# A change to a kernel

A Trainium2 kernel in raw Bass. Each change is traced through the code before it is run; then its result is given, and at the end why.

## The inputs

From the reference program:

~~~python
kernel_name = 'mk_sandwich_d1_jaxref_r4_401f01'
_drawn_inputs = setup_inputs
def setup_inputs(seed: int=0):
    np.random.seed(seed)
    _w = jnp.asarray
    def _L0_attn_setup():
        import jax, jax.numpy as jnp
        import numpy as np
        EMBED_DIM = 256
        NUM_HEADS = 16
        HEAD_DIM = EMBED_DIM // NUM_HEADS
        BATCH = 2
        SEQ = 512
        key = jax.random.key(seed)
        ks = jax.random.split(key, 9)
        f16 = jnp.float16
        def w(k):
            return (jax.random.normal(k, (EMBED_DIM, EMBED_DIM), dtype=jnp.float32) * 0.02).astype(f16)
        def b(k):
            return (jax.random.normal(k, (EMBED_DIM,), dtype=jnp.float32) * 0.02).astype(f16)
        hidden = (jax.random.normal(ks[0], (BATCH, SEQ, EMBED_DIM), dtype=jnp.float32) * 0.5).astype(f16)
        return {'hidden_states': hidden, 'wq': w(ks[1]), 'bq': b(ks[2]), 'wk': w(ks[3]), 'bk': b(ks[4]), 'wv': w(ks[5]), 'bv': b(ks[6]), 'wo': w(ks[7]), 'bo': b(ks[8])}
    _L0_attn_in = _L0_attn_setup()
    def _L0_ffn_setup():
        import jax, jax.numpy as jnp
        import numpy as np
        D, F, E, K = (256, 688, 8, 2)
        key = jax.random.key(seed)
        k0, k1, k2, k3, k4 = jax.random.split(key, 5)
        s = 0.02
        x = jax.random.normal(k0, (2, 128, D), jnp.float32)
        Ws = jax.random.normal(k1, (D, E), jnp.float32) * s
        bs = jnp.zeros((E,), jnp.float32)
        Wg = jax.random.normal(k2, (E, D, F), jnp.float32) * s
        Wu = jax.random.normal(k3, (E, D, F), jnp.float32) * s
        Wd = jax.random.normal(k4, (E, F, D), jnp.float32) * s
        return {'x': x, 'Ws': Ws, 'bs': bs, 'Wg': Wg, 'Wu': Wu, 'Wd': Wd}
    _L0_ffn_in = _L0_ffn_setup()
    _d = {'L0_attn_hidden_states': _L0_attn_in['hidden_states'], 'L0_attn_wq': _L0_attn_in['wq'], 'L0_attn_bq': _L0_attn_in['bq'], 'L0_attn_wk': _L0_attn_in['wk'], 'L0_attn_bk': _L0_attn_in['bk'], 'L0_attn_wv': _L0_attn_in['wv'], 'L0_attn_bv': _L0_attn_in['bv'], 'L0_attn_wo': _L0_attn_in['wo'], 'L0_attn_bo': _L0_attn_in['bo'], 'L0_ffn_Ws': _L0_ffn_in['Ws'], 'L0_ffn_bs': _L0_ffn_in['bs'], 'L0_ffn_Wg': _L0_ffn_in['Wg'], 'L0_ffn_Wu': _L0_ffn_in['Wu'], 'L0_ffn_Wd': _L0_ffn_in['Wd']}
    _x0 = _d['L0_attn_hidden_states']
    _d['L0_attn_hidden_states'] = jax.random.normal(jax.random.fold_in(jax.random.key(seed), 1), (8, 512, 256), dtype=_x0.dtype)
    del _x0
    return _d
def setup_inputs(seed=0):
    import zlib
    import numpy as np
    out = dict(_drawn_inputs(seed))
    spreads = {'L0_ffn_bs': (0.0, 0.1)}
    factors = {}
    for name, (base, spread) in spreads.items():
        noise = np.random.default_rng([zlib.crc32(name.encode()), seed]).standard_normal(out[name].shape)
        drawn = base * np.exp(spread * noise) if base else spread * noise
        out[name] = jnp.asarray(drawn.astype(out[name].dtype))
    for name, factor in factors.items():
        out[name] = (out[name] * factor).astype(out[name].dtype)
    return out
~~~

## The kernel

This version passes the check below. Parts that the changes do not touch are left out, as marked.

~~~python
from contextlib import ExitStack
import concourse.bass as bass
from concourse import mybir
ALU = mybir.AluOpType
ACT = mybir.ActivationFunctionType
AX = mybir.AxisListType
F32 = mybir.dt.float32
F16 = mybir.dt.float16
BF16 = mybir.dt.bfloat16
U32 = mybir.dt.uint32
P = 128
B, T, D = 8, 512, 256
H, HD = 16, 16
KD = D // P
QT = T // P
G, J = 4, 4
NT = B * QT
E, F = 8, 688
FC = -(-F // P)
# ... lines 20 to 26 stand in the diff
    return sum(T - P * kt for kt in key_tiles)
P_COL = {(kt, j): sum(width(tiles) for _, tiles in FILLS[:i]) + width(tiles[:m])
         for i, (j, tiles) in enumerate(FILLS) for m, kt in enumerate(tiles)}
P_COLS = sum(width(tiles) for _, tiles in FILLS)
TOP = 2
TS = 2 * P
REGION = B * T + TS
TILES = (TOP * B * T + E * (TS - 1)) // TS
SPARE_TILES = TILES - TOP * B * T // TS
ROWS = E * REGION + (SPARE_TILES + 1) * TS
RESULTS = TOP * B * T + (E + SPARE_TILES + 1) * TS
W = D + 4
GU_UP = (FC - 1) * P
GU_LAST = 2 * GU_UP
GU = GU_LAST + P // 2 + FR
PV_LAG = 7
LN_EPS = 1e-5
LN_EPS16 = 2.0 ** -24 * 168
WSCALE = 256.0
HSCALE = 64.0
MASK = -10000.0
INV_SCALE = float(HD) ** 0.5
def hold(eng, sem, value, spare):
    eng.wait_ge(sem, value)
    eng.sem_inc(spare, 1)
class Chain:
    def __init__(self, eng, sem, spare):
        self.eng, self.sem, self.spare, self.base, self.n = eng, sem, spare, 0, 0
    def link(self, ins):
        ins.then_inc(self.sem, 1)
        self.n += 1
        hold(self.eng, self.sem, self.base + self.n, self.spare)
    def mark(self, ins):
        ins.then_inc(self.sem, 1)
        self.n += 1
    def settle(self):
        hold(self.eng, self.sem, self.base + self.n, self.spare)
    def rebase(self, base):
        self.base, self.n = base, 0
def build(nc, x, wq, wk, wv, wo, bq, bk, bv, bo, ws, bs, wg, wu, wd, out):
    x1_dram = nc.dram_tensor("x1_rows", [NT * P, D], F16).ap()
    xs_dram = nc.dram_tensor("dispatch_rows", [ROWS, W // 2], F32).ap()
    ys_dram = nc.dram_tensor("expert_rows", [RESULTS, D], F32).ap()
    outer = ExitStack()
    with outer:
        def sb(stack, name, shape, dt):
            return stack.enter_context(nc.sbuf_tensor(name, shape, dt))
        def sem(name):
            return outer.enter_context(nc.semaphore(name))
        spare = sem("spare")
        bank = [outer.enter_context(nc.psum_tensor(f"bank{i}", [P, 512], F32)) for i in range(8)]
        keep = {
            "ident": sb(outer, "ident", [P, P], F16),
            "gu": [sb(outer, f"gu_part{i}", [P, E * KD * GU], F16) for i in range(2)],
            "wd": [sb(outer, f"wd_part{i}", [P, E * FC * D], F16) for i in range(2)],
            "slot": sb(outer, "slot", [P, QT, TOP], U32),
            "rows": sb(outer, "rows", [P, QT, TOP, W // 2], F32),
            "scattered": sem("scattered"),
            "fill": sb(outer, "fill", [P, E], F32),
            "first": sb(outer, "first", [P, E], F32),
# ... lines 87 to 94 stand in the diff
    for i in range(part * n // parts, (part + 1) * n // parts):
        t, r = i // TOP, i % TOP
        gp.indirect_dma_start(
            out=xs_dram[:, :], in_=keep["rows"][:, t, r, :], in_offset=None,
            out_offset=bass.IndirectOffsetOnAxis(ap=keep["slot"][:, t, r:r + 1], axis=0),
        ).then_inc(keep["scattered"], 16)
def attention(nc, sb, sem, spare, bank, keep, x, wq, wk, wv, wo, bq, bk, bv, bo, ws, bs, wg, wu, wd,
              x1_dram, xs_dram):
    x_v = x.rearrange("b (t p) d -> b p t d", p=P)
    x1_v = x1_dram.rearrange("(b t p) d -> b p t d", t=QT, p=P)
    ident = keep["ident"]
    stack = ExitStack()
    with stack:
        wq_sb = sb(stack, "wq_sb", [P, KD, G, P], F16)
        wk_sb = sb(stack, "wk_sb", [P, KD, G, P], F16)
        wv_sb = sb(stack, "wv_sb", [P, KD, D], F16)
        wo_sb = sb(stack, "wo_sb", [P, KD, D], F16)
        bq16 = sb(stack, "bq16", [P, G], F16)
        bk16 = sb(stack, "bk16", [P, G], F16)
        bq_sb = sb(stack, "bq_sb", [P, G], F32)
        bk_sb = sb(stack, "bk_sb", [P, G], F32)
        bv_sb = sb(stack, "bv_sb", [P, D], F16)
        bo_sb = sb(stack, "bo_sb", [P, D], F16)
        ws_f = sb(stack, "ws_f", [P, KD, E], F32)
        ws_r = sb(stack, "ws_r", [P, KD, E], F32)
        ws_part = sb(stack, "ws_part", [P, KD, 3, E], BF16)
        bs_sb = sb(stack, "bs_sb", [P, E], F32)
        mask = sb(stack, "mask", [P, T], F16)
        before = sb(stack, "before", [P, P], F16)
        ones = sb(stack, "ones", [P, P], F16)
        power = sb(stack, "power", [P, 2, QT], F32)
        wscale = sb(stack, "wscale", [P, 1], F32)
        iota8 = sb(stack, "iota8", [P, E], F32)
        x_sb = sb(stack, "x_sb", [P, QT, D], F16)
        xr_sb = sb(stack, "xr_sb", [P, QT, D], F16)
        xn = sb(stack, "xn", [P, QT, D], F16)
        xnT = sb(stack, "xnT", [P, KD, T], F16)
        qT = sb(stack, "qT", [P, G, T], F16)
        kT = sb(stack, "kT", [P, G, T], F16)
        va = sb(stack, "va", [P, G, QT, J, HD + 1], F16)
        v16 = sb(stack, "v16", [P, QT, J * HD], F16)
        nmax = sb(stack, "nmax", [P, 2, QT, P], F16)
        pT = sb(stack, "pT", [P, P_COLS], F16)
        unused = sb(stack, "unused", [P, 2, T], F16)
        rden = sb(stack, "rden", [P, QT, J], F32)
        att = sb(stack, "att", [P, QT, D], F16)
        attT = sb(stack, "attT", [P, KD, T], F16)
        y = sb(stack, "y", [P, QT, D], F16)
        x1 = sb(stack, "x1", [P, QT, D], F16)
        stats = sb(stack, "stats", [P, QT, 6], F32)
        mv = sb(stack, "mv", [P, QT, 2], F16)
        veps = sb(stack, "veps", [P, QT], F16)
        std = sb(stack, "std", [P, QT], F16)
        cen = sb(stack, "cen", [P, QT, D], F16)
        rstd = sb(stack, "rstd", [P, QT], F32)
        st_gu = sb(stack, "st_gu", [P, KD * F], F32)
        st_d = sb(stack, "st_d", [P, FC * D], F32)
        logit = sb(stack, "logit", [P, QT, E], F32)
        top = sb(stack, "top", [P, QT, E], F32)
# ... lines 154 to 164 left out
        rows16 = keep["rows"][:, :, :, :].bitcast(F16)
        slot, xn2 = keep["slot"], rows16[:, :, 0, 0:D]
        ids = sb(stack, "ids", [P, QT, TOP], F32)
        spare_ids = sb(stack, "spare_ids", [P, SPARE_TILES + 1, TS // P], F32)
        S_BANK, ST_BANK = (bank[0], bank[1]), (bank[2], bank[3])
        PV_BANK, Q_BANK, K_BANK, M_BANK = bank[4], bank[5], bank[6], bank[7]
        M16 = M_BANK[:, :].bitcast(F16)
        spares = pT[:, 0:(SPARE_TILES + 1) * (TS // P) * W].rearrange("p (e t w) -> p e t w", t=TS // P, w=W)
        OUT = PV_BANK[:, :].rearrange("p (t j c) -> p t j c", t=QT, j=J)
# ... lines 174 to 245 left out
        def places(b, which, part):
            if which == 1:
                return ((keep["wd"][part][:, bass.ds(b * (FC * D), FC * D)], st_d[:, :]),)
            dst = keep["gu"][part][:, bass.ds(b * (KD * GU), KD * GU)].rearrange("p (k c) -> p k c", k=KD)
# ... lines 250 to 254 left out
        with nc.Block() as block:
            @block.sync
            def _(sp):
# ... lines 258 to 266 left out
                def batch(b, first, in_last, more_x):
                    hold(sp, lo_ready, 3 * b + 1, spare)
                    load_gu(wu, b, u_in)
                    if not first:
                        hold(sp, x1_ready, b, spare)
                        sp.dma_start(x1_v[b - 1, :, :, :], x1[:, :, :]).then_inc(x1_out, 16)
                    load_x(xr_sb, b, xr_in)
                    if not in_last:
                        hold(sp, xn_ready, b + 2, spare)
                        if more_x:
                            load_x(x_sb, b + 2, x_in)
                        hold(sp, lo_ready, 3 * b + 2, spare)
                        load_d(b + 1)
                        hold(sp, lo_ready, 3 * b + 3, spare)
# ... lines 281 to 296 left out
                sp.dma_start(xs_dram[E * REGION:, :].rearrange("(e p t) w -> p e (t w)", p=P, t=TS // P),
# ... lines 298 to 304 left out
                sp.dma_start(x1_v[B - 1, :, :, :], x1[:, :, :]).then_inc(x1_out, 16)
# ... lines 306 to 308 left out
            def _(pool):
                gp = nc.gpsimd
                ch = Chain(pool, pool_const, spare)
                ch.link(gp.memset(power[:, 0, :], 0.5))
                ch.link(gp.memset(power[:, 1, :], -1.0))
                ch.link(gp.memset(wscale[:, :], WSCALE))
                ch.link(gp.memset(ones[:, :], 1.0))
                any_f = dict(allow_small_or_imprecise_dtypes=True)
                ch.link(gp.iota(spare_ids[:, :, :], [[TS, SPARE_TILES + 1], [1, TS // P]],
                                base=TOP * B * T + E * TS, channel_multiplier=TS // P, **any_f))
                ch.link(gp.iota(ids[:, :, :], [[TOP * P, QT], [1, TOP]], base=0, channel_multiplier=TOP, **any_f))
                pool.sem_inc(ids_ready, 1)
                ch.link(gp.iota(iota8[:, :], [[1, E]], base=0, channel_multiplier=0,
                                allow_small_or_imprecise_dtypes=True))
                ch.link(gp.iota(keep["fill"][:, :], [[REGION, E]], base=0, channel_multiplier=0,
                                allow_small_or_imprecise_dtypes=True))
                ch.link(gp.iota(keep["first"][:, :], [[REGION, E]], base=0, channel_multiplier=0,
                                allow_small_or_imprecise_dtypes=True))
                for part in keep["gu"]:
                    ch.link(gp.memset(part[:, :].rearrange("p (r c) -> p r c", c=GU)[:, :, GU_LAST + FR:GU_LAST + P // 2],
                                      0.0))
                ch.link(gp.memset(ident[:, :], 0.0))
                ch.link(gp.affine_select(out=ident[:, :], in_=ident[:, :], compare_op=ALU.not_equal, fill=1.0,
                                         base=0, pattern=[[-1, P]], channel_multiplier=1))
                ch.link(gp.memset(before[:, :], 0.0))
                ch.link(gp.affine_select(out=before[:, :], in_=before[:, :], compare_op=ALU.is_ge, fill=1.0,
                                         base=0, pattern=[[-1, P]], channel_multiplier=1))
                ch.link(gp.memset(mask[:, :], 0.0))
                diagonal = mask[:, T - P:T]
                ch.link(gp.affine_select(out=diagonal, in_=diagonal, compare_op=ALU.is_ge,
                                         fill=MASK * INV_SCALE, base=0, pattern=[[-1, P]], channel_multiplier=1))
                for g in range(G):
                    last = gp.memset(va[:, g, :, :, HD:HD + 1], 1.0)
# ... lines 342 to 344 left out
                def rsqrt(n):
                    hold(pool, var_ready, n + 1, spare)
                    gp.tensor_scalar(veps[:, :], mv[:, :, 1], LN_EPS16, None, ALU.add).then_inc(veps_ready, 1)
                    pool.wait_ge(veps_ready, n + 1)
                    gp.tensor_tensor(std[:, :], veps[:, :], power[:, 0, :], ALU.pow).then_inc(std_ready, 1)
                    pool.wait_ge(std_ready, n + 1)
                    gp.tensor_tensor(rstd[:, :], std[:, :], power[:, 1, :], ALU.pow).then_inc(rstd_ready, 1)
                def scale_stage(b, which):
                    stage, n, count = (st_gu, st_d, st_gu)[which], (KD * F, FC * D, KD * F)[which], 3 * b + which
                    pool.wait_ge(hi_ready, count + 1)
                    gp.tensor_tensor(stage[:, :], stage[:, :], wscale[:, 0:1].broadcast_to([P, n]),
                                     ALU.mult).then_inc(mul_ready, 1)
                def rest(b, which):
                    hold(pool, mul_ready, 3 * b + which + 1, spare)
                    for (dst, src), (high, _) in zip(places(b, which, 1), places(b, which, 0)):
                        last = gp.tensor_tensor(dst, src, high, ALU.subtract)
                    last.then_inc(lo_ready, 1)
                def cut(grp, c):
                    hold(pool, p_ready, NF * grp + J * (c + 1) + 2, spare)
                    tiles = TILES_OF[c]
                    at = P_COL[tiles[0], 0]
                    banks = pT[:, at:at + J * width(tiles)].rearrange("p (j n) -> p j n", j=J)
                    for kt in tiles:
                        at = P_COL[kt, 0] - P_COL[tiles[0], 0]
                        diagonal = banks[:, :, at:at + P]
                        last = gp.affine_select(out=diagonal, in_=diagonal, compare_op=ALU.is_ge, fill=0.0, base=0,
                                                pattern=[[0, J], [1, P]], channel_multiplier=-1)
                    last.then_inc(cut_ready, 1)
                def batch(b, first, in_last, scattering):
                    for g in range(G):
                        for c in range(CUTS):
# ... lines 376 to 383 left out
                            if at == (1, 0) and scattering:
                                hold(pool, slot_ready, b - 1, spare)
                                hold(pool, copy_ready, b - 1, spare)
                            if at in AT_SCATTER and scattering:
                                scatter_rows(gp, keep, xs_dram, AT_SCATTER.index(at), len(AT_SCATTER))
                            if at == (1, 2) and not first:
                                rsqrt(3 * b - (1 if in_last else 0))
                            if at == (2, 0):
                                if scattering:
                                    pool.wait_ge(keep["scattered"], 16 * TOP * QT * (b - 1))
# ... lines 394 to 410 left out
                hold(pool, slot_ready, B - 1, spare)
                hold(pool, copy_ready, B - 1, spare)
                scatter_rows(gp, keep, xs_dram, 0, 1)
                rsqrt(3 * B - 2)
                pool.wait_ge(keep["scattered"], 16 * TOP * QT * (B - 1))
# ... lines 416 to 418 left out
            def _(act):
# ... lines 420 to 455 left out
                def batch(b, first, in_last):
                    for g in range(G):
                        grp = G * b + g
                        for i, (j, tiles) in enumerate(FILLS):
                            lo, hi = P_COL[tiles[0], j], P_COL[tiles[0], j] + width(tiles)
# ... lines 461 to 498 left out
            def _(dve):
                v = nc.vector
                ch = Chain(dve, dve_chain, spare)
                wch = Chain(dve, ws_chain, spare)
# ... lines 503 to 534 left out
                def take_v(grp, g):
                    dve.wait_ge(v_mm, grp + 1)
                    v.tensor_copy(v16[:, :, :], M_BANK[:, 0:QT * J * HD].rearrange("p (t c) -> p t c", t=QT)
                                  ).then_inc(v16_ready, 1)
                    dve.wait_ge(v16_ready, grp + 1)
                    for t in range(QT):
                        last = v.tensor_tensor(va[:, g, t, :, 0:HD],
                                               v16[:, t, :].rearrange("p (j d) -> p j d", j=J),
                                               bv_sb[:, 64 * g:64 * (g + 1)].rearrange("p (j d) -> p j d", j=J), ALU.add)
                    last.then_inc(v_out, 1)
                def maxima(grp, g, i):
                    j, tiles = S_FILLS[i]
                    at = 0
                    hold(dve, s_mm, NF * grp + i + 1, spare)
                    for qt in tiles:
                        n = P * (qt + 1)
                        last = v.tensor_tensor_reduce(
                            out=unused[:, i % 2, at:at + n], in0=S_BANK[i % 2][:, at:at + n], in1=mask[:, T - n:T],
                            scale=-1.0, scalar=3.0e38, op0=ALU.add, op1=ALU.min,
# ... lines 554 to 556 left out
                def take_att(grp, g):
                    dve.wait_ge(pv_mm, NF * (grp + 2))
                    o = PV_BANK[:, :].rearrange("p (t j c) -> p t j c", t=QT, j=J)
                    ch.link(v.reciprocal(rden[:, :, :], o[:, :, :, HD]))
                    for t in range(QT):
                        last = v.tensor_tensor(att[:, t, 64 * g:64 * (g + 1)].rearrange("p (j d) -> p j d", j=J),
                                               o[:, t, :, 0:HD],
                                               rden[:, t, :].unsqueeze(2).broadcast_to([P, J, HD]), ALU.mult)
# ... lines 565 to 570 left out
                def bias_y(b):
                    dve.wait_ge(y_out, 2 * b + 2)
                    for t in range(QT):
                        last = v.tensor_tensor(y[:, t, :], y[:, t, :], bo_sb[:, :], ALU.add)
                    last.then_inc(y16_ready, 1)
                def add_x(b):
# ... lines 577 to 579 left out
                    v.tensor_tensor(x1[:, :, :], xr_sb[:, :, :], y[:, :, :], ALU.add).then_inc(x1_ready, 1)
                def finish(b, n, at):
# ... lines 582 to 599 left out
                    elif at in (11, 12):
                        if at == 11:
                            dve.wait_ge(x1_ready, b + 1)
                        norm_stats(x1, at - 11)
                    elif at == 13:
                        norm_moments(n + 1)
                    elif at in (14, 15):
                        norm_centre(x1, n + 1, at - 14)
# ... lines 608 to 613 left out
                def route(b, at):
                    if at == 0:
                        dve.wait_ge(logit_mm, b + 1)
                        v.tensor_tensor(logit[:, :, :], LOGITS, bs_sb[:, :].unsqueeze(1).broadcast_to([P, QT, E]),
                                        ALU.add).then_inc(logit_out, 1)
                    elif at == 1:
                        hold(dve, logit_out, b + 1, spare)
# ... lines 621 to 638 left out
                    elif at == 5:
                        ch.settle()
                        v.tensor_tensor(both[:, :, :], pick[0][:, :, :], pick[1][:, :, :], ALU.add
                                        ).then_inc(both_ready, 1)
                def slots(b, at):
                    if at == 0:
                        dve.wait_ge(rank_mm, b + 1)
                        ch.mark(v.tensor_tensor(row[:, :, :], RANKS,
                                                keep["fill"][:, :].unsqueeze(1).broadcast_to([P, QT, E]), ALU.add))
                        dve.wait_ge(e1_ready, b + 1)
                        ch.mark(v.tensor_scalar(den[:, :], e1[:, :], 1.0, None, ALU.add))
                    elif at == 1:
                        ch.settle()
                        v.tensor_tensor(keep["fill"][:, :], keep["fill"][:, :], TOTAL, ALU.add).then_inc(rank_out, 1)
# ... lines 653 to 662 left out
                    elif at == 3:
                        ch.settle()
                        v.tensor_copy(slot[:, :, :], slotf[:, :, :])
                        v.tensor_copy(keep["rows"][:, :, :, :].bitcast(U32)[:, :, :, D // 2], ids[:, :, :])
                        v.tensor_copy(keep["rows"][:, :, :, D // 2 + 1], wts[:, :, :]
                                      ).then_inc(slot_ready, 1)
                        ch.mark(v.tensor_scalar(ids[:, :, :], ids[:, :, :], float(TOP * T), None, ALU.add))
# ... lines 670 to 745 left out
            def _(pe):
# ... lines 747 to 767 left out
                def scores_qk(g, i):
                    (j, tiles), at = S_FILLS[i], 0
                    for qt in tiles:
# ... lines 771 to 775 left out
                def scores_kq(g, i):
                    (j, tiles), at = FILLS[i], 0
                    for kt in tiles:
# ... lines 779 to 789 left out
                def values(grp, g, i):
                    j, tiles = FILLS[i]
                    if j == 0:
                        pe.wait_ge(cut_ready, CUTS * grp + i // J + 1)
                    for kt in tiles:
# ... lines 795 to 874 left out
                            if g == 0:
                                pe.wait_ge(xnT_ready, b + 2)
                            pe.wait_ge(q_out, q_uses(grp, False) + 1)
                            project_q(g)
                            pe.wait_ge(k_out, grp + 4)
                            if g == 1 and not first:
                                pe.wait_ge(y_out, 2 * b)
                            if g == 3 and not first:
                                pe.wait_ge(rank_out, b)
                            project_k(g)
                        for i in range(NF - PV_LAG, NF):
                            values(grp, g, i)
                        if not in_last:
                            if g > 0:
                                pe.wait_ge(v_out, grp + 4)
                            if g == 1 and not first:
                                pe.wait_ge(attT_out, b)
                            if g == 3 and not first:
                                pe.wait_ge(xn2T_out, b)
                            project_v(g)
                pe.wait_ge(const_ready, 1)
                pe.wait_ge(xn_ready, 1)
                transpose4(xn, xnT_mm)
                pe.wait_ge(w_in, 16 * 10)
                pe.wait_ge(xnT_ready, 1)
                def first_projections(g, use):
                    if use:
                        pe.wait_ge(q_out, use)
                    project_q(g)
                    if g:
                        pe.wait_ge(k_out, g)
                    project_k(g)
                    if g:
                        pe.wait_ge(v_out, g)
                    project_v(g)
                def first_scores(grp):
                    pe.wait_ge(k_out, grp + 1)
                    for i in range(NF):
                        n = NF * grp + i
                        if n >= 2:
                            pe.wait_ge(s_max, n - 1)
                        scores_qk(grp, i)
                for g in range(G - 1):
                    first_projections(g, g)
                pe.wait_ge(q_out, G - 1)
                first_scores(0)
                pe.wait_ge(s_max, NF)
                add_maxima(0)
                first_projections(G - 1, G)
                first_scores(1)
                batch(0, True, False)
                with pe.Fori(1, B - 1) as b:
                    batch(b, False, False)
                batch(B - 1, False, True)
                pe.wait_ge(att_out, G * B)
                transpose4(att, attT_mm)
                project_out(B - 1)
                pe.wait_ge(xn2_ready, B)
                transpose4(xn2, xn2T_mm)
# ... lines 934 to 940 stand in the diff
    TAIL = [(i // 2, i % 2) for i in range(2 * PAIRS, NTILE)]
    TT = TS // P
    CP = FC // 2
    M_MAX = B * T // TS
    ident, gu_part, wd_part = keep["ident"], keep["gu"], keep["wd"]
    stack = ExitStack()
    with stack:
        iota_m = sb(stack, "iota_m", [P, M_MAX], F32)
        iota_i = sb(stack, "iota_i", [P, NTILE], F32)
        one8 = sb(stack, "one8", [P, E], F32)
        pads = sb(stack, "pads", [P, E, TT, W // 2], F32)
        pad_ids = sb(stack, "pad_ids", [P, E, TT], F32)
        fill_u = sb(stack, "fill_u", [P, E], U32)
        count = sb(stack, "count", [P, E], F32)
        over = sb(stack, "over", [P, E, M_MAX], F32)
        tiles = sb(stack, "tiles", [P, E], F32)
        cum = sb(stack, "cum", [P, E], F32)
        past = sb(stack, "past", [P, NTILE, E], F32)
        pastn = sb(stack, "pastn", [P, NTILE, E], F32)
        own = sb(stack, "own", [P, NTILE], F32)
        begun = sb(stack, "begun", [P, NTILE], F32)
        rowf = sb(stack, "rowf", [P, NTILE], F32)
        ownc = sb(stack, "ownc", [P, NTILE], F32)
        table = sb(stack, "table", [P, 2, NTILE], U32)
        xin = [sb(stack, f"xin{j}", [P, TT, W // 2], F32) for j in range(2)]
        xin16 = [x[:, :, :].bitcast(F16) for x in xin]
        dest = [sb(stack, f"dest{j}", [P, TT], U32) for j in range(2)]
        share = [sb(stack, f"share{j}", [P, TT], F32) for j in range(2)]
        xT = [sb(stack, f"xT{j}", [P, KD, TS], F16) for j in range(2)]
        act_g = sb(stack, "act_g", [P, CP, 2 * TS], F32)
        hid = sb(stack, "hid", [P, CP, 2 * TS], F32)
        h1 = sb(stack, "h1", [P, CP, 2 * TS], F16)
        h2 = sb(stack, "h2", [P, CP, 2 * TS], F16)
        y_sb = [sb(stack, f"y_sb{j}", [P, TT, D], F32) for j in range(2)]
        G_BANK, U_BANK, Y_BANK = bank[0:3], bank[3:6], bank[6:8]
        XT16 = G_BANK[0][:, 0:KD * TS // 2].bitcast(F16)
        consts = sem("consts")
        plan = sem("plan")
        table_ready = sem("table_ready")
        pad_ready = sem("pad_ready")
        padded = sem("padded")
        xin_in = [sem(f"xin_in{j}") for j in range(2)]
        xT_mm = sem("xT_mm")
        xT_ready = sem("xT_ready")
        up_mm = sem("up_mm")
        silu_ready = sem("silu_ready")
        hid_ready = sem("hid_ready")
        h1_ready = sem("h1_ready")
        h2_ready = sem("h2_ready")
        down_mm = sem("down_mm")
        y_ready = sem("y_ready")
        taken = sem("taken")
        ys_out = [sem(f"ys_out{j}") for j in range(2)]
        def block_of(n):
            if n < CP - 1:
                return slice(0, P), n, slice(0, 2 * TS), G_BANK[n][:, :], U_BANK[n][:, :]
            c = CP - 1
            if n == c:
                return slice(0, P), c, slice(0, TS), G_BANK[c][:, 0:TS], G_BANK[c][:, TS:2 * TS]
            both = U_BANK[c][:, 0:TS]
            return slice(0, FR), c, slice(TS, 2 * TS), both[0:FR, :], both[P // 2:P // 2 + FR, :]
        NB = CP + 1
        def rows_of(dram, row):
            return dram[bass.ds(row, TS), :].rearrange("(t p) d -> p t d", p=P)
        with nc.Block() as block:
            @block.sync
            def _(sp):
                def load(h, j):
                    row = sp.value_load(table[0:1, 0, bass.ds(2 * h + j, 1)], min_val=0, max_val=ROWS - TS)
                    sp.dma_start(xin[j][:, :, :], rows_of(xs_dram, row)).then_inc(xin_in[j], 16)
                sp.wait_ge(pad_ready, 1)
                for e in range(E):
                    row = sp.value_load(fill_u[0:1, e:e + 1], min_val=0, max_val=ROWS - TS)
                    sp.dma_start(xs_dram[bass.ds(row, TS), :].rearrange("(p t) w -> p (t w)", p=P),
                                 pads[:, e, :, :].rearrange("p t w -> p (t w)")).then_inc(padded, 16)
                sp.wait_ge(table_ready, 1)
                sp.wait_ge(padded, 16 * E)
                sp.wait_ge(keep["scattered"], 16 * TOP * QT * B)
                for j in range(2):
                    load(0, j)
                def reload(h, j):
                    hold(sp, xT_mm, 2 * h + j + 1, spare)
                    hold(sp, taken, 2 * h + j + 1, spare)
                    load(h + 1, j)
                with sp.Fori(0, (NTILE - 2) // 2) as h:
                    for j in range(2):
                        reload(h, j)
                for i in range((NTILE - 2) // 2 * 2, NTILE - 2):
                    reload(i // 2, i % 2)
            @block.gpsimd
            def _(pool):
                gp = nc.gpsimd
                any_f = dict(allow_small_or_imprecise_dtypes=True)
                gp.iota(iota_m[:, :], [[TS, M_MAX]], base=0, channel_multiplier=0, **any_f).then_inc(consts, 1)
                gp.iota(iota_i[:, :], [[1, NTILE]], base=0, channel_multiplier=0, **any_f).then_inc(consts, 1)
                gp.memset(one8[:, :], 1.0).then_inc(consts, 1)
                gp.iota(pad_ids[:, :, :], [[TS, E], [1, TT]], base=TOP * B * T, channel_multiplier=TT, **any_f
                        ).then_inc(consts, 1)
                scatter_rows(gp, keep, xs_dram, 0, 1)
                def store(h, j):
                    hold(pool, y_ready, 2 * h + j + 2, spare)
                    for t in range(TT):
                        gp.indirect_dma_start(
                            out=ys_dram[:, :], in_=y_sb[j][:, t, :], in_offset=None,
                            out_offset=bass.IndirectOffsetOnAxis(ap=dest[j][:, t:t + 1], axis=0),
                        ).then_inc(ys_out[j], 16)
                with pool.Fori(0, PAIRS) as h:
                    for j in range(2):
                        store(h, j)
                for h, j in TAIL:
                    store(h, j)
                for j in range(2):
                    pool.wait_ge(ys_out[j], 16 * TT * ((NTILE - j + 1) // 2))
            @block.scalar
            def _(act):
                sc = nc.scalar
                def take_xT(i, j):
                    act.wait_ge(xT_mm, i + 1)
                    sc.activation(xT[j][:, :, :], XT16.rearrange("p (k t) -> p k t", k=KD), ACT.Copy
                                  ).then_inc(xT_ready, 1)
                def tile(i, j, is_last):
                    def silu(n):
                        rows, c, cols, gate, _ = block_of(n)
                        act.wait_ge(up_mm, NB * i + n + 1)
                        sc.activation(act_g[rows, c, cols], gate, ACT.Silu, scale=1.0 / WSCALE
                                      ).then_inc(silu_ready, 1)
                    def high(n):
                        rows, c, cols, _, _ = block_of(n)
                        act.wait_ge(hid_ready, NB * i + n + 1)
                        act.wait_ge(down_mm, i + 1)
                        sc.activation(h1[rows, c, cols], hid[rows, c, cols], ACT.Copy).then_inc(h1_ready, 1)
                    for n in range(NB - 2):
                        silu(n)
                        high(n)
                    silu(NB - 2)
                    silu(NB - 1)
                    high(NB - 2)
                    high(NB - 1)
                    if not is_last:
                        take_xT(i + 1, 1 - j)
                take_xT(0, 0)
                with act.Fori(0, PAIRS) as h:
                    for j in range(2):
# ... lines 1084 to 1087 left out
            def _(dve):
                v = nc.vector
                dve.sem_inc(y_ready, 1)
                ch = Chain(dve, plan, spare)
                v.tensor_copy(fill_u[:, :], keep["fill"][:, :])
# ... lines 1093 to 1095 left out
                ch.link(v.tensor_tensor(count[:, :], keep["fill"][:, :], keep["first"][:, :], ALU.subtract))
                ch.link(v.tensor_tensor(over[:, :, :], count[:, :].unsqueeze(2).broadcast_to([P, E, M_MAX]),
                                        iota_m[:, :].unsqueeze(1).broadcast_to([P, E, M_MAX]), ALU.is_gt))
                ch.link(v.reduce_sum(tiles[:, :], over[:, :, :], AX.X))
                ch.link(v.tensor_tensor_scan(cum[:, :], one8[:, :], tiles[:, :], 0.0, ALU.mult, ALU.add))
                ch.link(v.tensor_tensor(past[:, :, :], iota_i[:, :].unsqueeze(2).broadcast_to([P, NTILE, E]),
                                        cum[:, :].unsqueeze(1).broadcast_to([P, NTILE, E]), ALU.is_ge))
                v.tensor_tensor(pastn[:, :, :], past[:, :, :], tiles[:, :].unsqueeze(1).broadcast_to([P, NTILE, E]),
# ... lines 1104 to 1108 left out
                ch.link(v.scalar_tensor_tensor(rowf[:, :], own[:, :], float(REGION), rowf[:, :], ALU.mult, ALU.add))
# ... lines 1110 to 1112 left out
                def tile(h, j, first):
                    i = 2 * h + j
                    dve.wait_ge(xin_in[j], 16 * h + 16)
                    if not first:
                        dve.wait_ge(ys_out[j], 16 * TT * h)
# ... lines 1118 to 1138 left out
                    for t in range(TT):
# ... lines 1140 to 1150 left out
            def _(pe):
                mm = nc.tensor.matmul
                def transpose_rows(h, j):
                    pe.wait_ge(xin_in[j], 16 * h + 16)
                    for k in range(KD):
                        for t in range(TT):
# ... lines 1157 to 1159 left out
                def up(i, j, c, col):
                    last = None
                    for half in range(2):
                        n, cols = 2 * c + half, slice(TS * half, TS * (half + 1))
                        if half and c == CP - 1:
                            last.then_inc(up_mm, 1)
                        if n < FC - 2:
                            sources = ((G_BANK[c][:, cols], n * P, P), (U_BANK[c][:, cols], GU_UP + n * P, P))
                        elif n == FC - 2:
                            sources = ((G_BANK[c][:, 0:TS], n * P, P), (G_BANK[c][:, TS:2 * TS], GU_UP + n * P, P))
                        else:
                            sources = ((U_BANK[c][:, 0:TS], GU_LAST, GU - GU_LAST),)
                        for dst, at, width in sources:
                            for s in range(2 * KD):
                                k, part = s // 2, s % 2
                                last = mm(dst[0:width, :], gu_part[part][:, bass.ds(col + (k * GU + at), width)],
                                          xT[j][:, k, :], start=(s == 0), stop=(s == 2 * KD - 1))
                    last.then_inc(up_mm, 1)
                def expert_of(i):
                    return pe.value_load(table[0:1, 1, bass.ds(i, 1)], min_val=0, max_val=E - 1)
                def down(i, col, is_last):
                    following = None
                    for c in range(FC):
                        if c == FC - 2 and not is_last:
                            following = expert_of(i + 1)
                        rows = P if c < FC - 1 else FR
                        if c % 2 == 0:
                            pe.wait_ge(h1_ready, NB * i + c // 2 + 1)
                        for s, (h, w) in enumerate(((h1, 0), (h1, 1), (h2, 0))):
                            for t in range(TT):
                                if c % 2 == 0 and s == 2 and t == 0:
                                    pe.wait_ge(h2_ready, NB * i + c // 2 + 1)
                                if c == FC - 2 and s == 2 and t == TT - 1:
                                    pe.wait_ge(h2_ready, NB * i + NB)
                                at = (c % 2) * TS + t * P
                                last = mm(Y_BANK[t][:, 0:D], h[0:rows, c // 2, at:at + P],
                                          wd_part[w][0:rows, bass.ds(col + c * D, D)],
                                          start=(c == 0 and s == 0), stop=(c == FC - 1 and s == 2))
                    last.then_inc(down_mm, 1)
                    return following
                def tile(h, j, is_last, expert):
                    i = 2 * h + j
                    col_gu, col_d = expert * (KD * GU), expert * (FC * D)
                    pe.wait_ge(xT_ready, i + 1)
                    for c in range(CP):
                        up(i, j, c, col_gu)
                    if not is_last:
                        pe.wait_ge(silu_ready, NB * i + 1)
                        transpose_rows(h + j, 1 - j)
                    pe.wait_ge(y_ready, i + 1)
                    return down(i, col_d, is_last)
                pe.sem_inc(down_mm, 1)
                pe.wait_ge(table_ready, 1)
                transpose_rows(0, 0)
                LOOPS = (NTILE - 1) // UNROLL
                with pe.Fori(0, LOOPS) as h:
                    expert = expert_of(UNROLL * h)
                    for n in range(UNROLL):
                        expert = tile(UNROLL // 2 * h + n // 2, n % 2, False, expert)
# ... lines 1219 to 1234 stand in the diff
        stats = [sb(stack, f"stats3_{j}", [P, TT, 6], F32) for j in range(2)]
        mv = [sb(stack, f"mv3_{j}", [P, TT, 2], F32) for j in range(2)]
        std = [sb(stack, f"std3_{j}", [P, TT], F32) for j in range(2)]
# ... lines 1238 to 1244 stand in the diff
        var_ready = sem("var_ready3")
        std_ready = sem("std_ready3")
        nrm_ready = sem("nrm_ready")
        fin = sem("fin")
        stored = [sem(f"stored{j}") for j in range(2)]
        with nc.Block() as block:
            @block.sync
# ... lines 1252 to 1259 stand in the diff
                for j in range(2):
# ... lines 1261 to 1273 stand in the diff
                    sp.wait_ge(stored[j], 8 * N + 16)
            @block.gpsimd
            def _(pool):
# ... lines 1277 to 1289 stand in the diff
                with act.Fori(0, N // 2) as h:
                    for j in range(2):
                        act.wait_ge(var_ready, 2 * h + j + 1)
                        nc.scalar.activation(std[j][:, :], mv[j][:, :, 1], ACT.Sqrt, bias=eps[:, 0:1]
                                             ).then_inc(std_ready, 1)
            @block.vector
            def _(dve):
                v = nc.vector
                ch = Chain(dve, cchain, spare)
                def step(h, j, first=False, second=False, last=False):
                    n = 2 * h + j
                    ch.rebase(2 * n)
                    if first:
                        ch.n = 1
                    if not (first or second):
                        dve.wait_ge(nrm_ready, n - 1)
                    if not last:
                        dve.wait_ge(ys_in[j], 16 * h + 16)
                        v.tensor_tensor(total[j][:, :, :], ys[j][:, :, 0:D], ys[j][:, :, D:2 * D], ALU.add
                                        ).then_inc(sum_ready, 1)
                    if not first:
                        dve.wait_ge(std_ready, n)
                        ch.mark(v.reciprocal(rstd[1 - j][:, :], std[1 - j][:, :]))
                    if not last:
                        dve.wait_ge(sum_ready, n + 1)
                        for t in range(TT):
                            done = v.bn_stats(stats[j][:, t, :], total[j][:, t, :])
                        ch.mark(done)
                    ch.settle()
                    if not last:
                        for t in range(TT):
                            done = v.bn_aggr(mv[j][:, t, :], stats[j][:, t, :])
                        done.then_inc(var_ready, 1)
                    if not first:
                        dve.wait_ge(fin, n)
                        for t in range(TT):
                            done = v.tensor_scalar(nrm[1 - j][:, t, :], total[1 - j][:, t, :], mv[1 - j][:, t, 0:1],
                                                   rstd[1 - j][:, t:t + 1], ALU.subtract, ALU.mult)
                        done.then_inc(nrm_ready, 1)
                dve.sem_inc(cchain, 1)
                step(0, 0, first=True)
                step(0, 1, second=True)
                with dve.Fori(1, N // 2) as h:
                    for j in range(2):
                        step(h, j)
                step(N // 2, 0, last=True)
_OUT = ("out_0", (B, T, D), "float32")
def kernel(**inputs):
    import numpy as np
    import concourse.bacc as bacc
    from concourse.bass_utils import run_bass_kernel_spmd
    a = {k: np.ascontiguousarray(v) for k, v in inputs.items()}
    def by_head(w):
        w = w.T.reshape(KD, P, G, J, HD)
        r = np.zeros((KD, P, G, J, 32), w.dtype)
        r[..., :HD] = w
        return np.ascontiguousarray(r.reshape(KD, P, G, P).transpose(1, 0, 2, 3))
    def bias_by_head(b, fill):
        r = np.zeros((G, J, 32), b.dtype)
        r[..., :HD] = b.reshape(G, J, HD)
# ... lines 1350 to 1369 left out
~~~

## The check

Each version is built for the chip and then run in the instruction-level simulator with its race detector on. The run must end, and the outputs must be finite and agree with the reference within bounds. A version can fail by a data race, a semaphore race, a deadlock, NaN or inf, wrong values, a read of memory that it has not written, or a refusal by the build. The simulator fills memory that was never written with NaN and refuses most reads of bytes that still belong to an earlier tile.

## Change 1, to the kernel above

~~~diff
--- before.py
+++ after.py
@@ -20,7 +20,7 @@
 FR = F - (FC - 1) * P
 TILES_OF = ((0,), (1, 3), (2,))
 FILLS = [(j, tiles) for tiles in TILES_OF for j in range(J)]
-S_FILLS = [(j, tiles) for tiles in ((1,), (2, 0), (3,)) for j in range(J)]
+S_FILLS = [(j, tiles) for tiles in ((2, 0), (1,), (3,)) for j in range(J)]
 CUTS = len(TILES_OF)
 NF = len(FILLS)
 def width(key_tiles):
@@ -87,8 +87,10 @@
         }
         attention(nc, sb, sem, spare, bank, keep, x, wq, wk, wv, wo, bq, bk, bv, bo, ws, bs, wg, wu, wd,
                   x1_dram, xs_dram)
-        experts(nc, sb, sem, spare, bank, keep, xs_dram, ys_dram)
-        combine(nc, sb, sem, spare, keep, x1_dram, ys_dram, out)
+        x1_all = sb(outer, "x1_all", [P, NT, D], F16)
+        x1_in = sem("x1_in")
+        experts(nc, sb, sem, spare, bank, keep, x1_all, x1_in, x1_dram, xs_dram, ys_dram)
+        combine(nc, sb, sem, spare, x1_all, x1_in, ys_dram, out)
     return nc
 def scatter_rows(gp, keep, xs_dram, part, parts):
     n = TOP * QT
@@ -934,7 +936,7 @@
                 pe.wait_ge(y_out, 2 * B)
                 logits(B - 1)
                 ranks(B - 1)
-def experts(nc, sb, sem, spare, bank, keep, xs_dram, ys_dram):
+def experts(nc, sb, sem, spare, bank, keep, x1_all, x1_in, x1_dram, xs_dram, ys_dram):
     NTILE = TILES
     PAIRS = (NTILE - 1) // 2
     UNROLL = 4
@@ -1219,16 +1221,14 @@
                 expert = expert_of(UNROLL * LOOPS)
                 for i in range(UNROLL * LOOPS, NTILE):
                     expert = tile(i // 2, i % 2, i == NTILE - 1, expert)
-def combine(nc, sb, sem, spare, keep, x1_dram, ys_dram, out):
+def combine(nc, sb, sem, spare, x1_all, x1_in, ys_dram, out):
     TT = 2
     N = NT // TT
-    x1_v = x1_dram.rearrange("(i t p) d -> i p t d", t=TT, p=P)
     ys_v = ys_dram[0:TOP * B * T, :].rearrange("(i t p r) d -> i p t (r d)", t=TT, p=P, r=TOP)
     out_v = out.rearrange("b (h t p) d -> (b h) p t d", t=TT, p=P)
     stack = ExitStack()
     with stack:
         ys = [sb(stack, f"ys{j}", [P, TT, TOP * D], F32) for j in range(2)]
-        x1 = [sb(stack, f"x1c{j}", [P, TT, D], F16) for j in range(2)]
         total = [sb(stack, f"total{j}", [P, TT, D], F32) for j in range(2)]
         res = [sb(stack, f"res{j}", [P, TT, D], F32) for j in range(2)]
         nrm = [sb(stack, f"nrm{j}", [P, TT, D], F32) for j in range(2)]
@@ -1238,7 +1238,6 @@
         rstd = [sb(stack, f"rstd3_{j}", [P, TT], F32) for j in range(2)]
         eps = sb(stack, "eps", [P, 1], F32)
         ys_in = [sem(f"ys_in{j}") for j in range(2)]
-        x1_in = [sem(f"x1_in{j}") for j in range(2)]
         sum_ready = sem("sum_ready")
         eps_ready = sem("eps_ready")
         cchain = sem("cchain")
@@ -1252,8 +1251,6 @@
             def _(sp):
                 def load(h, j):
                     sp.dma_start(ys[j][:, :, :], ys_v[2 * h + j, :, :, :]).then_inc(ys_in[j], 16)
-                def load_x1(h, j):
-                    sp.dma_start(x1[j][:, :, :], x1_v[2 * h + j, :, :, :]).then_inc(x1_in[j], 16)
                 def store(h, j):
                     hold(sp, fin, 2 * h + j + 3, spare)
                     sp.dma_start(out_v[2 * h + j, :, :, :], res[j][:, :, :]).then_inc(stored[j], 16)
@@ -1261,13 +1258,11 @@
                     sp.sem_inc(stored[j], 16)
                 for j in range(2):
                     load(0, j)
-                    load_x1(0, j)
                 with sp.Fori(0, N // 2 - 1) as h:
                     for j in range(2):
                         hold(sp, sum_ready, 2 * h + j + 1, spare)
                         load(h + 1, j)
                         store(h, j)
-                        load_x1(h + 1, j)
                 for j in range(2):
                     store(N // 2 - 1, j)
                 for j in range(2):
@@ -1277,13 +1272,14 @@
                 gp = nc.gpsimd
                 gp.memset(eps[:, :], LN_EPS).then_inc(eps_ready, 1)
                 pool.sem_inc(fin, 2)
+                pool.wait_ge(x1_in, 16)
                 with pool.Fori(0, N // 2) as h:
                     for j in range(2):
                         n = 2 * h + j
-                        pool.wait_ge(x1_in[j], 16 * h + 16)
                         pool.wait_ge(stored[j], 16 * h + 16)
                         pool.wait_ge(nrm_ready, n + 1)
-                        gp.tensor_tensor(res[j][:, :, :], nrm[j][:, :, :], x1[j][:, :, :], ALU.add).then_inc(fin, 1)
+                        gp.tensor_tensor(res[j][:, :, :], nrm[j][:, :, :], x1_all[:, bass.ds(n * TT, TT), :],
+                                         ALU.add).then_inc(fin, 1)
             @block.scalar
             def _(act):
                 act.wait_ge(eps_ready, 1)
~~~

### Trace

1. The diff, hunk by hunk.
- `S_FILLS`: the order of its tile groups goes from `(1,), (2, 0), (3,)` to `(2, 0), (1,), (3,)`. It touches `S_BANK`, `unused`, the order of maxima, `s_mm` and `s_max`.
- `build`: new outer buffer `x1_all` [P, NT, D] F16 and semaphore `x1_in`; new arguments for `experts` and `combine`, where `keep` and `x1_dram` are dropped for `combine`.
- `experts` signature: adds `x1_all, x1_in, x1_dram`.
- `combine` signature: loses `x1_v`, the two `x1c` buffers and the two `x1_in` semaphores.
- `combine` sync block: `load_x1` and both its calls go.
- `combine` gpsimd block: one `pool.wait_ge(x1_in, 16)` before the loop; the add reads `x1_all[:, bass.ds(n * TT, TT), :]`.

2. `S_FILLS`: does a bank overflow? With i = 0 to 3 the fill is (2, 0): `n = P * (qt + 1)` gives 384 for qt 2 and 128 for qt 0, 512 fp32 in all, exactly one 2 KiB bank. For i = 4 to 7 it is 256 columns, for i = 8 to 11 it is 512. There are still 12 fills, so `NF * grp + i + 1` counts the same and `S_BANK[i % 2]` alternates as before. `scores_qk` and `maxima` both take `S_FILLS[i]`, so producer and consumer stay paired. `first_scores` waits `s_max` at `n - 1` from n = 2, which is order-blind.

3. Does the reorder move a maximum to a place read before it is written? `add_maxima(0)` at the start follows `pe.wait_ge(s_max, NF)`, a wait for all 12. The steady loop's placing and the output index of `maxima` are in lines left out, so nothing more is settled there. The printed lines give no fault.

4. Call against signature. `experts(nc, sb, sem, spare, bank, keep, x1_all, x1_in, x1_dram, xs_dram, ys_dram)` matches in number and order. `combine(nc, sb, sem, spare, x1_all, x1_in, ys_dram, out)` matches too. Does `combine` still need `keep`? Its printed body uses `ys`, `total`, `res`, `nrm`, `stats`, `mv`, `std`, `rstd` and `eps`, never `keep`. This closes.

5. Space. `x1_all` costs 32 * 256 * 2 = 16384 bytes per partition, and it lives through `experts`. GU = 1280 + 64 + 48 = 1392, so the two `gu` parts take 2 * 44544 = 89088; the `wd` parts take 49152; `rows` takes 4160. That is about 142.7 thousand bytes with `ident` and the small ones. In `experts`, `pads` 8320, `xin` 2080, `act_g` and `hid` 12288, `h1` and `h2` 6144, `xT` 2048, `y_sb` 4096 and the planning tables come to about 39.5 thousand. The total is near 198.6 thousand, against about 208 KiB usable (212992 bytes) by the Trainium skill's SBUF page. It fits with over 10 KiB spare. `attention` has closed its own stack before `x1_all` is made.

6. The new operand. `x1_all[:, bass.ds(n * TT, TT), :]` is an SBUF slice; at h = 0, j = 0 it starts at 0, at h = 0, j = 1 at 2, at h = 15... N = 16, so h stops at 7, and the last n = 15 starts at 30 and covers 30 and 31 of 32. It is in bounds. GpSimd reads SBUF only here, which is legal, and the shape [P, 2, 256] matches `nrm` and `res`.

7. Who writes `x1_all`, and who raises `x1_in`? The removed `load_x1` held the only printed increments of the old pair: `.then_inc(x1_in[j], 16)`. The new semaphore is made by `x1_in = sem("x1_in")`. The new signature of `experts` receives both names together with `x1_dram`, so a load would be expected in its body.

8. Could that load be in a line left out? The hunk `@@ -934,7 +936,7 @@` ends at `UNROLL = 4` with an offset of +2, and the next, `@@ -1219,16 +1221,14 @@`, begins with the same offset of +2. No hunk lies between them, so the body of `experts` is that of the passing version line for line. In that version the signature had no `x1_all`, `x1_in` or `x1_dram`, and a working body could not refer to them. Its printed sync block loads `xin`, writes `pads` and ends with `reload(i // 2, i % 2)`.

9. The other places. `build` only allocates and passes. `combine`'s sync block after the change issues `load`, `store` and the `stored` waits. `attention` never receives the names. So `x1_in` stays at 0 and `x1_all` is never written.

10. Does the wait block, or is it passed? `pool.wait_ge(x1_in, 16)` needs 16; nothing increments, so it never passes. Just before it, `pool.sem_inc(fin, 2)` sets `fin` to 2, and no `gp.tensor_tensor` on `res` follows.

11. The rest of the block by hand. SP issues `load(0, 0)` and `load(0, 1)`; at h = 0, j = 0 it passes `sum_ready` at 1, issues `load(1, 0)`, and in `store(0, 0)` holds for `fin` at 3. `fin` is 2, so SP stops.
- VectorE: `step(0, 1)` needs `fin` 1 and makes `nrm_ready` 1. `step(1, 0)`, n = 2, sees `ys_in[0]` at 32 and `fin` at 2, and makes `nrm_ready` 2. `step(1, 1)`, n = 3, needs `ys_in[1]` at 32, but `load(1, 1)` was never issued; it stops.
- ScalarE has served `var_ready` up to 3 and waits for 4.
All four engines stand still.

12. Would uninitialised `x1_all` be met first? Its only read comes after the blocked wait, so no NaN or unwritten read is reached. A race on it would need a write, and there is none.

13. Forecast. The attention and expert stages have no fault in the printed lines; the reorder in `S_FILLS` is the one open spot, and its counts agree. The certain fault on every schedule is the GpSimd wait on `x1_in` that no instruction meets, with SP held at `fin` 3 behind it. The run is expected to hang in `combine`.

Verdict before the run: it deadlocks (chance of passing: 3 in 100).

### Result

The version deadlocked.

~~~text
DeadlockException: Deadlock detected!
simulate(): machine quiescent with 8 timeline(s) still parked — deadlock:
  The program has branches, so an instruction said to be still to come may never run.
  Core 0: PL is stuck at I-7893 (RegisterMove, just after kernel.py:1273): x1_in (Sem162) is 0 and must be >= 16. Nothing found on this core adds to it.
  Core 0: DVE is stuck at I-8013 (TensorTensor, kernel.py:1304): ys_in1 (Sem183) is 16 and must be >= 32. SP I-7867 (DMACopy, kernel.py:1253) would add 16, but comes 6 instructions after I-7851, where SP is stuck.
  Core 0: PE is stuck at I-8049 (EventSemaphore): barrier_Pool_Activation_PE_DVE_SP_release (Sem97) is 0 and must be >= 1. PL I-8056 (EventSemaphore) would add 4, but comes 14 instructions after I-7893, where PL is stuck.
  Core 0: ACT is stuck at I-7948 (Activation, kernel.py:1289): var_ready3 (Sem187) is 3 and must be >= 4. DVE I-8007 (BNStatsAggregate, kernel.py:1317) adds 1 on each pass of its loop, and DVE is stuck in that loop at I-8013; 1 more instruction would add to it.
  Core 0: SP is stuck at I-7851 (EventSemaphore, just before kernel.py:1256): fin (Sem190) is 2 and must be >= 3. PL I-7907 (TensorTensor, kernel.py:1281) would add 1, but comes 5 instructions after I-7893, where PL is stuck; 1 more instruction would add to it.
~~~

## Trying a fix

Steps 7 to 10 found it: PL is stuck because x1_in (Sem162) is 0 and needs 16. Nothing loads x1_all. The repair needs one DMA covering all 32 row tiles and adding 16; the experts SP block receives every name and does not wait on combine.

~~~diff
--- before.py
+++ after.py
@@ -1021,4 +1021,5 @@
                 for j in range(2):
                     load(0, j)
+                sp.dma_start(x1_all[:, :, :], x1_dram.rearrange("(i p) d -> p i d", p=P)).then_inc(x1_in, 16)
                 def reload(h, j):
                     hold(sp, xT_mm, 2 * h + j + 1, spare)
~~~

The DMA puts row 128 * i + p at x1_all[p, i], the order that bass.ds(n * TT, TT) reads, and its single increment meets the wait of 16. SBUF is unchanged and was already built. The load relies on attention completing its x1_rows stores, likely in a left-out wait, since the passing combine read them without one. The values after the S_FILLS reorder remain unseen, a smaller risk. Chance of passing: 90 in 100.

The patched version passed the check.

The run confirms the cause: the wait on `x1_in` is met, and the check ends with matching outputs; the patched version was not run on a chip. The patch cures the fault and gives up no part of the change. It relies on the stores to `x1_rows` being awaited in left-out lines of `attention`, as the forecast marks. The `S_FILLS` reorder passed only together with the rest, so no run tested it alone.

## Why change 1 failed

The rule comes from the code and the message: a wait for a count that a semaphore has not yet reached needs instructions that raise it to that count. Before the change, `load_x1` both filled the `x1` buffers and raised their semaphores, so each wait in `combine` had its load. The change kept a wait and dropped both. A chip would hang too (not run); the Trainium skill's hang page lists unsatisfiable semaphore waits as a cause.

The trace in hindsight. The forecast before the first run was right, by the right cause. Step 8 decided it: the diff has no hunk between the signature of `experts` and its end, and the equal +2 offsets agree, so the left-out lines there could not hold the load. Step 10 then turned the missing increment into a block, and step 11's values hold in the run.

Two details of the trace are off, and neither touches the verdict. Step 1 lists `x1_v`, the `x1c` buffers and the `x1_in` semaphores under the signature of `combine`; they stood in its body, and the signature lost `keep` and `x1_dram`. Step 11 counts four engines standing still; the message shows PE as a fifth, waiting at a barrier that GpSimd must still reach.

Step 3 left the `S_FILLS` reorder partly on left-out lines. The patched version keeps that order and the `x1_all` space and passed, which settles both for the checker.

To carry over. When a change replaces per-tile loads by one preloaded buffer with a new semaphore, find the instruction that fills the buffer and raises the semaphore. Names passed into a function are no evidence; a diff with no hunk in its body shows that the body never changed.
